# A change to a kernel

A Trainium2 kernel in raw Bass for eight cores. Each change is traced through the code before it is run; then its result is given, and at the end why.

## The inputs

From the reference program:

~~~python
kernel_name = 'mk_adj_preln_d4_adj_r2_cc2d4e'
~~~

The reference program's inputs, by name, type and shape, before any split over the cores:

~~~text
x: float32 [8, 1024, 128]
adj: float32 [8, 1024, 1024]
L0_gnn_eps: float32 [1]
L0_gnn_W1: float32 [128, 256]
L0_gnn_b1: float32 [256]
L0_gnn_W2: float32 [256, 128]
L0_gnn_b2: float32 [128]
L1_gnn_W: float32 [128, 128]
L1_gnn_b: float32 [128]
L2_gnn_W_q: float32 [128, 128]
L2_gnn_W_k: float32 [128, 128]
L2_gnn_W_v: float32 [128, 128]
L2_gnn_W_e: float32 [8, 1]
L2_gnn_W_o: float32 [128, 128]
L3_gnn_W: float32 [4, 128, 128]
L3_gnn_w1: float32 [4, 128]
L3_gnn_b1: float32 [4]
L3_gnn_w2: float32 [4, 128]
L3_gnn_b2: float32 [4]
L3_gnn_alpha: float32 [4]
L3_gnn_bias: float32 [4, 128]
~~~

## The kernel

This version passes the check below. Parts that the changes do not touch are left out, as marked.

~~~python
from contextlib import ExitStack
import numpy as np
import concourse.bass as bass
from concourse import mybir
F32 = mybir.dt.float32
BF16 = mybir.dt.bfloat16
I32 = mybir.dt.int32
ALU = mybir.AluOpType
ACT = mybir.ActivationFunctionType
AX = mybir.AxisListType
P = 128
MASKED = -1.0e30
PENALTY = 1.0e9
LN_EPS = 1e-5
TINY = 1e-20
LEAK = 0.2
def graph_layers(nc, x_in, adj_rows, adj_cols, early_in, late_in, w3_rows_in, out, scratch, shifts, rho_row, sizes):
    _, T, D = x_in.shape
    N = T * P
    C1, H, H3 = sizes["hidden"] // P, sizes["heads"], sizes["gat_heads"]
    HD = D // H
    HALF = 512
    NH = N // HALF
    PARTS = 3
    KS = 6 * HD
    RING = 8
    SCALE = float(HD) ** -0.5
    HT = T // 2
    LN_ACT = T - 2
    WARM = (10, 14, 20, 14, 4, 18, 3)
    assert D == P and NH == 2 and H == 8 and T == 8 and H3 == 4
    uses, count = {}, [0] * 4
    def use(unit, *key):
        uses[key] = (unit, count[unit])
        count[unit] += 1
# ... lines 36 to 48 left out
    DIRECT = 2
    MAX_ORDER = [0, 2, 3, 4, 1, 5, 6, 7]
# ... lines 51 to 56 left out
    FOLDS = 6
# ... lines 58 to 62 left out
    use(3, "pv", 1)
    BLOCKS = [(j, g) for j in range(T) for g in range(2)]
    HG = H // 2
    for j, g in BLOCKS:
        for h in range(HG * g, HG * g + HG):
            use(h % 2, "score", j, h)
    for k in range(NH):
        use(k, "oN", k)
    for k in range(NH):
        use(2 + k, "oT", k)
    for k in range(NH):
        use(k, "wo", k)
    use(2, "hT", 3)
    use(3, "f12")
    use(2, "f2t")
    use(2, "f2b")
    use(2, "ca")
    for t in range(T):
        use((t + 1) % 2, "fts", t)
    use(3, "rho")
    for c in range(T // 2):
        use(3, "base", c)
    for h in range(H3):
        use(h % 2, "acc", h)
    VW = P + 1
    ACC_W = VW + 1
    ACC_PARTS = [(0, 1, 2), (3, 4, 5), (6, 7)]
    with ExitStack() as ctx:
        def sb(name, shape, dt=F32):
            return ctx.enter_context(nc.sbuf_tensor(name, shape, dt))
        def sem(name):
            return ctx.enter_context(nc.semaphore(name))
        U = [ctx.enter_context(nc.psum_tensor(f"U{i}", [P, N], F32)) for i in range(4)]
        fields = {}
        def pack(tensor, widths):
            at = 0
            for name, width in widths.items():
                fields[name] = tensor[:, at:at + width]
                at += width
            assert at == tensor.shape[1]
# ... lines 103 to 111 left out
        bgr, wec, b31c, b32c, alc = (fields[k] for k in ("bg", "we", "b31", "b32", "alpha"))
# ... lines 113 to 127 left out
        val, expo, elu_total = adjN[:, 4, :], adjN[:, 5, :], adjN[:, 6, :]
        adjT = sb("adjT", [P, T, N])
        pm = sb("pm", [P, 2 * 2 * N])
        hb = pm[:, :].rearrange("p (t c) -> p t c", t=T)
# ... lines 132 to 137 left out
        V_END = T * H3 * VW
        vals = s32[:, 0:V_END].rearrange("p (t h d) -> p t h d", t=T, h=H3)
# ... lines 140 to 152 left out
        hT = sb("hT", [P, N])
        tmpT = sb("tmpT", [P, N])
        caT = sb("caT", [P, N])
# ... lines 156 to 158 left out
        RD = len(rd)
# ... lines 160 to 173 left out
        sm3 = sb("sm3", [P, 3, H3])
        f2p, f2x, cb = sm3[:, 0, :], sm3[:, 1, :], sm3[:, 2, :]
        f2top = f2x[0:H3, 0:1]
        r1 = sb("r1", [P, H3, T])
# ... lines 178 to 218 left out
        tile_used = sem("tile_used")
        f2_part = sem("f2_part")
        rho_small = sem("rho_small")
        rho_clipped = sem("rho_clipped")
        rho_out = sem("rho_out")
        rho_in = [sem(f"rho_in{h}") for h in range(H3)]
        decays = sem("decays")
        d_ready = sem("d_ready")
        k_ready = sem("k_ready")
        hb_ready = sem("hb_ready")
        rd_ready = sem("rd_ready")
        mixed = sem("mixed")
        ones_col = sem("ones_col")
        acc_part = sem("acc_part")
        val_ready = sem("val_ready")
        exp_ready = sem("exp_ready")
        elu_done = sem("elu_done")
        block = ctx.enter_context(nc.Block())
        def wait_full(eng, *key):
            u, n = uses[key]
            eng.wait_ge(full[u], n + 1)
            return U[u]
        def wait_free(*key):
            u, n = uses[key]
            nc.tensor.wait_ge(free[u], n + 1)
            return U[u]
        def wait_read(eng, *key):
            u, n = uses[key]
            eng.wait_ge(free[u], n + 2)
        def wait_fold(eng, h, step):
            eng.wait_ge(folded, fold_order.index((h, step)) + 1)
        def apart(eng):
            eng.sem_inc(passed, 1)
        def wait_normalised(eng, i, t):
            if t < LN_ACT:
                eng.wait_ge(h_ready, i * LN_ACT + t + 1)
            else:
                eng.wait_ge(h_rest, i + 1)
        def freed(ins, *key):
            return ins.then_inc(free[uses[key][0]], 1)
        def filled(ins, *key):
            return ins.then_inc(full[uses[key][0]], 1)
        E0 = T * H
        W0 = T * H + T
        def sums_of(h, part):
            u, at = (U[h % 2], (part[0] // 3) * HALF) if part[0] < 6 else (U[2], (h % 2) * HALF)
            return u[:, at:at + len(part) * ACC_W].rearrange("p (t c) -> p t c", c=ACC_W)[:, :, P]
        def acc_of(h, t):
            if t < 6:
                at = (t // 3) * HALF + (t % 3) * ACC_W
                return U[h % 2][:, at:at + VW]
            at = (h % 2) * HALF + (t - 6) * ACC_W
            return U[2][:, at:at + VW]
        @block.sync
        def _(sp):
            for k in range(2):
                c = slice(k * HT, (k + 1) * HT)
                sp.dma_start(xin[:, c, :], x_in[:, c, :]).then_inc(x_loaded[k], 16)
            sp.dma_start(early[:, :], early_in).then_inc(early_loaded, 16)
            for t in range(T):
                sp.dma_start(adjT[:, t, :], adj_cols[t]).then_inc(cols_in[t], 16)
            for t in range(T):
                sp.dma_start(adjN[:, t, :], adj_rows[t]).then_inc(rows_in[t], 16)
            sp.dma_start(late[:, :], late_in).then_inc(late_loaded, 16)
            sp.dma_start(ring[:, 2, :], w3_rows_in).then_inc(w3v_loaded, 16)
            for s in range(2):
                sp.wait_ge(parts_ready, s + 1)
                sp.dma_start(scratch[s].rearrange("k r n -> r k n"), parts[:, s, :, :]).then_inc(parts_out, 16)
            sp.wait_ge(parts_out, 32)
            for s, dst in ((0, qs), (1, ks)):
                src = scratch[s].rearrange("k (h d) n -> k d h n", h=H)
                order = (0, 0, 0, 1, 1, 2) if s == 0 else (0, 1, 2, 0, 1, 0)
                for i, k in enumerate(order):
                    sp.dma_start(dst[i * HD:(i + 1) * HD, :, :], src[k]).then_inc(stacked, 16)
            for c in range(2):
                wait_read(sp, "maxT", c)
                sp.dma_start(shifts[c * 4 * N:(c + 1) * 4 * N].rearrange("(k p) -> k p", p=P), mrow[:, c, :]).then_inc(shift_out, 16)
                sp.wait_ge(shift_out, 16 * c + 16)
                sp.dma_start(qs[KS:KS + 1, 4 * c:4 * c + 4, :].rearrange("a h n -> a (h n)"),
                             shifts[c * 4 * N:(c + 1) * 4 * N].unsqueeze(0)).then_inc(shift_in[c], 16)
            wait_read(sp, "rho")
            sp.dma_start(rho_row.rearrange("(k p) -> k p", p=P), rho_rows).then_inc(rho_out, 16)
            sp.wait_ge(rho_out, 16)
            for h in range(H3):
                sp.dma_start(rho[h], rho_row[h * N:(h + 1) * N].unsqueeze(0).to_broadcast([P, N])).then_inc(rho_in[h], 16)
            for k, part in enumerate(ACC_PARTS):
                c = slice(part[0], part[-1] + 1)
                sp.wait_ge(out_ready, k + 1)
                sp.dma_start(out[:, c, :], elu_total.rearrange("p (t d) -> p t d", t=T)[:, c, :]).then_inc(x_stored, 16)
            sp.wait_ge(x_stored, len(ACC_PARTS) * 16)
        @block.gpsimd
        def _(pool):
            nc.gpsimd.memset(ident[:, :], 0.0).then_inc(setup_pool, 1)
            nc.gpsimd.memset(one, 1.0).then_inc(setup_pool, 1)
            nc.gpsimd.memset(mhalf, -0.5).then_inc(setup_pool, 1)
            nc.gpsimd.memset(minus_one, -1.0).then_inc(setup_pool, 1)
            pool.wait_ge(setup_pool, 4)
            nc.gpsimd.affine_select(out=ident[:, :], in_=ident[:, :], compare_op=ALU.not_equal, fill=1.0,
                                    base=0, pattern=[[-1, P]], channel_multiplier=1).then_inc(setup_pool, 1)
            pool.wait_ge(setup_pool, 5)
            def norm(k, between=None):
                for half in range(2):
                    c = slice(half * HT, half * HT + HT)
                    pool.wait_ge(ln_var, 2 * k + half + 1)
                    nc.gpsimd.tensor_tensor(rstd[:, c], ve[:, c], mhalf[:, c], ALU.pow).then_inc(ln_rstd, 1)
                    if half == 0 and between:
                        between()
            def degree_power(k):
                c = slice(k * HT, (k + 1) * HT)
                pool.wait_ge(deg_ok, k + 1)
                nc.gpsimd.tensor_tensor(dpos[:, c], degc[:, c], mhalf[:, c], ALU.pow).then_inc(deg_power, 1)
# ... lines 330 to 334 left out
            wait_normalised(pool, 0, T - 1)
            nc.gpsimd.tensor_tensor(xin[:, :, :], xin[:, :, :], b2r.unsqueeze(1).to_broadcast([P, T, P]), ALU.add).then_inc(x_based, 1)
            degree_power(0)
            norm(1, between=lambda: degree_power(1))
# ... lines 339 to 347 left out
            for j in range(T):
# ... lines 349 to 352 left out
                apart(pool)
                nc.gpsimd.tensor_scalar(m0[:, :], adjT[:, j, :], 0.0, MASKED, ALU.is_equal, ALU.mult).then_inc(m0_ready, 1)
                pool.wait_ge(m0_ready, j + 1)
                if j >= 2:
# ... lines 357 to 369 left out
            for t in range(T):
                nc.gpsimd.tensor_tensor(hb[:, t, :].rearrange("p (h d) -> p h d", h=H3), b3r,
                                        hN[:, t, :].unsqueeze(1).to_broadcast([P, H3, P]), ALU.add).then_inc(hb_ready, 1)
        @block.scalar
        def _(act):
            def normalise(k, src):
                for t in range(LN_ACT):
                    if t % HT == 0:
                        act.wait_ge(ln_coef, 2 * k + t // HT + 1)
                    nc.scalar.activation(hN[:, t, :], src[:, t, :], ACT.Relu, bias=nm[:, t:t + 1],
                                         scale=rstd[:, t:t + 1]).then_inc(h_ready, 1)
            def to_sbuf(dst, *key):
                u = wait_full(act, *key)
                freed(nc.scalar.activation(dst, u[:, :], ACT.Copy), *key)
            def to_sbuf_halves(dst, *key):
                u = wait_full(act, *key)
                nc.scalar.activation(dst[:, 0:HALF], u[:, 0:HALF], ACT.Copy).then_inc(half_out, 1)
                freed(nc.scalar.activation(dst[:, HALF:N], u[:, HALF:N], ACT.Copy), *key)
            def row_sum(t):
                act.wait_ge(rows_in[t], 16)
                nc.scalar.activation(dump, adjN[:, t, :], ACT.Copy, accum_out=asum[:, t:t + 1]).then_inc(plain_sum, 1)
                act.wait_ge(plain_sum, t + 1)
            def exp_sum(t):
                act.wait_ge(adj_max, t + 1)
                nc.scalar.activation(dump, adjN[:, t, :], ACT.Exp, bias=namax[:, t:t + 1],
                                     accum_out=esum[:, t:t + 1]).then_inc(adj_sum, 1)
                act.wait_ge(adj_sum, t + 1)
            def shift_row(c):
                u = wait_full(act, "maxT", c)
                freed(nc.scalar.activation(mrow[:, c, :], u[0:4 * T, 0:P], ACT.Copy), "maxT", c)
# ... lines 400 to 403 left out
            row_sum(3)
            act.wait_ge(early_loaded, 16)
            for c in range(C1):
                u = wait_full(act, "hid", c)
                freed(nc.scalar.activation(hid[:, c, :], u[:, :], ACT.Relu, bias=b1c[:, c:c + 1]), "hid", c)
            for t in range(HT, T):
# ... lines 410 to 417 left out
            to_sbuf_halves(hT, "hT", 2)
            u = wait_full(act, "q")
            nc.scalar.activation(parts[:, 0, 0, :], u[:, :], ACT.Copy, scale=SCALE)
            freed(nc.scalar.activation(tmpT[:, :], u[:, :], ACT.Copy, scale=SCALE), "q")
            u = wait_full(act, "v")
            freed(nc.scalar.activation(va[:, :, :, 0:HD], u[:, :].rearrange("p (t h d) -> p t h d", t=T, h=H), ACT.Copy), "v")
            for h in range(H):
                if h >= 2:
                    wait_fold(act, h - 2, FOLDS - 1)
                for t in MAX_ORDER:
                    if t >= DIRECT:
# ... lines 429 to 432 left out
            for b, (j, g) in enumerate(BLOCKS):
                for h4 in range(HG):
                    n = b * HG + h4
                    wait_read(act, "score", j, HG * g + h4)
                    nc.scalar.activation(ring[:, n % RING, :], ring[:, n % RING, :], ACT.Exp).then_inc(weights, 1)
            for k in range(NH):
                u = wait_full(act, "pv", 1)
                c = slice(k * HALF, (k + 1) * HALF)
                ins = nc.scalar.activation(hT[:, c], u[:, c], ACT.Copy)
                if k == 0:
                    ins.then_inc(pv_half, 1)
                else:
                    freed(ins, "pv", 1)
            def exp_adj(j):
                act.wait_ge(d_ready, j + 1)
                act.wait_ge(tile_used, E0 + j - RING + 1)
                nc.scalar.activation(ring[:, j, :], adjT[:, j, :], ACT.Exp).then_inc(weights, 1)
            def penalty(j):
                act.wait_ge(weights, E0 + j + 1)
                nc.scalar.activation(adjT[:, j, :], adjT[:, j, :], ACT.Exp, scale=PENALTY).then_inc(k_ready, 1)
            exp_adj(0)
            for k in range(NH):
                u = wait_full(act, "oT", k)
                freed(nc.scalar.activation(hT[:, k * HALF:(k + 1) * HALF], u[:, 0:HALF], ACT.Copy), "oT", k)
            for j in range(1, 4):
# ... lines 458 to 460 left out
            for j in range(4, T):
                exp_adj(j)
            nc.scalar.activation(vals[:, :, :, P], one.unsqueeze(1).to_broadcast([P, T, H3]), ACT.Copy).then_inc(ones_col, 1)
            wait_read(act, "f2b")
            nc.scalar.activation(td[:, :, :], f2m[:, :, :], ACT.Exp)
            nc.scalar.activation(dj[:, :, :], f2m[:, :, :], ACT.Exp, scale=LEAK).then_inc(decays, 1)
            nc.scalar.activation(rhoN[:, :, :].rearrange("p h t -> p t h"), f1x[:, :, :], ACT.Exp, scale=-(1.0 - LEAK)).then_inc(rho_small, 1)
            penalty(0)
            u = wait_full(act, "rho")
            freed(nc.scalar.activation(rho_rows, u[0:H3 * T, 0:P], ACT.Copy), "rho")
            for j in range(1, T):
                penalty(j)
            def scaled_rho(h, j):
                n = h * T + j
                if n >= RD:
                    act.wait_ge(mixed, n - RD + 1)
                else:
                    act.wait_ge(decays, 1)
                if j == 0:
                    act.wait_ge(rho_in[h], 16)
                nc.scalar.activation(rd[n % RD], rho[h], ACT.Copy, scale=dj[:, j, h:h + 1]).then_inc(rd_ready, 1)
            def elu_exp(h):
                act.wait_ge(val_ready, h + 1)
                if h:
                    act.wait_ge(elu_done, h)
                nc.scalar.activation(expo, val, ACT.Exp, bias=minus_one).then_inc(exp_ready, 1)
            for h in range(H3):
                for j in range(T):
                    if h >= 2 and j == 4:
                        elu_exp(h - 2)
                    scaled_rho(h, j)
                    if h == 0 and j == 3:
                        act.wait_ge(tile_used, W0)
                        freed(nc.scalar.activation(caT[:, :], U[2][:, :], ACT.Copy), "ca")
            h = H3 - 1
            elu_exp(h - 1)
            act.wait_ge(elu_done, h)
            for k, part in enumerate(ACC_PARTS):
                c = slice(part[0] * P, (part[-1] + 1) * P)
                act.wait_ge(val_ready, h + 1 + k)
                nc.scalar.activation(expo[:, c], val[:, c], ACT.Exp, bias=minus_one).then_inc(exp_ready, 1)
        @block.tensor
        def _(pe):
            for i in range(4):
                pe.sem_inc(free[i], 1)
            pe.wait_ge(setup_pool, 5)
            def half(ap, i):
                return ap[:, i * HALF:(i + 1) * HALF]
            def halves(u, lhsT, rhs, second=None):
                for i in range(NH):
                    if i and second:
                        second()
                    last = pe.matmul(half(u, i), lhsT, half(rhs, i), start=True, stop=True)
                return last
            def made(*key):
                wait_read(pe, *key)
            def half_made(i):
                pe.wait_ge(half_out, i + 1)
            def aggregate(i, diag):
                u = wait_free("agg", i)
                for m in range(T):
                    if i == 0:
                        pe.wait_ge(cols_in[m], 16)
                    wait_normalised(pe, i, m)
                    for k in range(NH):
                        pe.matmul(half(u, k), hN[:, m, :], half(adjT[:, m, :], k), start=(m == 0), stop=False, skip_group_check=True)
                    last = pe.matmul(u[:, m * P:(m + 1) * P], hN[:, m, :], diag, start=False, stop=(m == T - 1), skip_group_check=True)
                filled(last, "agg", i)
            def features_up(k, *key):
                u = wait_free(*key)
                for t in range(T):
                    if t == HT:
                        keep_clock(WARM[4])
                    wait_normalised(pe, k, t)
                    last = pe.transpose(u[:, t * P:(t + 1) * P], hN[:, t, :], ident[:, :])
                filled(last, *key)
            def keep_clock(count):
                for _ in range(count):
                    pe.matmul(U[3][:, 0:P], ident[:, :], ident[:, :], start=True, stop=True)
            keep_clock(WARM[0])
            pe.wait_ge(setup_dve, 1)
            aggregate(0, identE[:, :])
            half_made(0)
            pe.wait_ge(early_loaded, 16)
            for c in range(C1):
# ... lines 546 to 585 left out
            def turn_shifts(c):
                u = wait_free("maxT", c)
                pe.wait_ge(mneg_ready, c + 1)
                apart(pe)
                filled(pe.transpose(u[0:4 * T, 0:P], mneg[:, 4 * c:4 * c + 4, :].rearrange("p h t -> p (h t)"), ident[:, :]), "maxT", c)
# ... lines 591 to 605 left out
            def attend(b, k):
                j, g = BLOCKS[b]
                pv = U[uses["pv", g][0]]
                if k == 0:
                    pe.wait_ge(weights, (b + 1) * HG)
                for h4 in range(HG):
                    last = pe.matmul(pv[32 * h4:32 * h4 + 32, k * HALF:(k + 1) * HALF], va[:, j, HG * g + h4, :],
                                     half(ring[:, (b * HG + h4) % RING, :], k),
                                     start=(j == 0), stop=(j == T - 1), tile_position=(0, 32 * h4), skip_group_check=True)
                if k == 1:
                    last.then_inc(tile_used, HG)
            pe.wait_ge(stacked, 192)
            pe.wait_ge(ones_row, 1)
            made("v")
            wait_free("pv", 0)
            for b, (j, g) in enumerate(BLOCKS):
                if j == 0:
                    pe.wait_ge(shift_in[g], 16)
                for h4 in range(HG):
# ... lines 625 to 635 left out
                    if b and h4 >= 2:
                        attend(b - 1, h4 - 2)
            pe.wait_ge(tile_used, T * H - HG)
            pe.sem_inc(full[uses["pv", 0][0]], 1)
            attend(len(BLOCKS) - 1, 0)
            attend(len(BLOCKS) - 1, 1)
            pe.wait_ge(tile_used, T * H)
            pe.sem_inc(full[uses["pv", 1][0]], 1)
            for k in range(NH):
# ... lines 645 to 656 left out
                made("oN", k)
                for t in range(HT):
                    last = pe.transpose(u[:, t * P:(t + 1) * P], hN[:, k * HT + t, :], ident[:, :])
                filled(last, "oT", k)
            for k in range(NH):
                u = wait_free("wo", k)
                made("oT", k)
                for t in range(HT):
                    n = k * HT + t
                    last = pe.matmul(u[:, t * P:(t + 1) * P], hT[:, n * P:(n + 1) * P], wT[:, 4, :], start=True, stop=True)
                filled(last, "wo", k)
            keep_clock(WARM[3])
            features_up(3, "hT", 3)
            half_made(3)
            def softmax_adj(j):
                u = wait_free("ca") if j == 0 else U[uses[("ca",)][0]]
                pe.wait_ge(weights, E0 + j + 1)
                for k in range(NH):
                    last = pe.matmul(half(u, k), hN[:, j, :], half(ring[:, j, :], k), start=(j == 0), stop=(j == T - 1),
                                     skip_group_check=True)
                last.then_inc(tile_used, 1)
            def features(t):
                u = wait_free("fts", t)
                filled(pe.matmul(u[:, 0:H3 * P], hT[:, t * P:(t + 1) * P], fields["w3"], start=True, stop=True), "fts", t)
            u = wait_free("f12")
            pe.wait_ge(u12_ready, 1)
            for t in range(T):
                if t == HT:
                    made("hT", 3)
                last = pe.matmul(u[:, t * 2 * H3:(t + 1) * 2 * H3], hT[:, t * P:(t + 1) * P], u12[:, :, :].rearrange("p k h -> p (k h)"),
                                 start=True, stop=True)
            filled(last, "f12")
            features(0)
            u = wait_free("f2t")
            pe.wait_ge(f2_part, 1)
            filled(pe.transpose(u[0:H3, 0:P], f2p, ident[:, :]), "f2t")
            features(1)
            u = wait_free("f2b")
            filled(pe.matmul(u[:, 0:H3], f2top.to_broadcast([H3, P]), ident[0:H3, 0:H3], start=True, stop=True), "f2b")
            for t in range(2, 4):
                softmax_adj(t - 2)
                features(t)
            u = wait_free("rho")
            pe.wait_ge(rho_clipped, 1)
            filled(pe.transpose(u[0:H3 * T, 0:P], rhoN[:, :, :].rearrange("p h t -> p (h t)"), ident[:, :]), "rho")
            for t in range(4, T):
                features(t)
                softmax_adj(t - 2)
            softmax_adj(T - 2)
            softmax_adj(T - 1)
            def base(c):
                u = wait_free("base", c)
                made("ca")
                pe.wait_ge(w3a_ready, 1)
                for i in range(2):
                    t = 2 * c + i
                    last = pe.matmul(half(u, i), caT[:, t * P:(t + 1) * P], w3a, start=True, stop=True)
                filled(last, "base", c)
            def weigh(h, j, t):
                return pe.matmul(acc_of(h, t), ring[:, j, t * P:(t + 1) * P], vals[:, j, h, :],
                                 start=(j == 0 and t in (0, 3, 6)), stop=(j == T - 1), skip_group_check=True)
            LAST_J = 5
            pe.wait_ge(ones_col, 1)
            for h in range(H3):
                wait_free("acc", h)
                for j in range(LAST_J if h == H3 - 1 else T):
                    pe.wait_ge(mixed, h * T + j + 1)
                    for t in range(T):
                        if j == 0 and t == 6:
                            if h < 2:
                                made("ca")
                            else:
                                pe.wait_ge(val_ready, h - 1)
                        last = weigh(h, j, t)
                    last.then_inc(tile_used, 1)
                    if h == 0 and j >= 4:
                        base(j - 4)
            pe.wait_ge(mixed, H3 * T)
            for part in ACC_PARTS:
                for j in range(LAST_J, T):
                    for t in part:
                        last = weigh(H3 - 1, j, t)
                last.then_inc(acc_part, 1)
        @block.vector
        def _(dve):
            V = nc.vector
            steps = [0]
            def own(ins):
                steps[0] += 1
                ins.then_inc(own_dve, 1)
                dve.wait_ge(own_dve, steps[0])
            def own_freed(ins, *key):
                freed(ins, *key)
                wait_read(dve, *key)
            def layer_norm(i, src, ready=None, with_degree=False):
                def coefficients(k):
                    c = slice(k * HT, k * HT + HT)
                    dve.wait_ge(ln_rstd, 2 * i + k + 1)
                    if with_degree:
                        dve.wait_ge(deg_power, k + 1)
                        own(V.tensor_tensor(dinv[:, c], deg[:, c], dpos[:, c], ALU.mult))
                        own(V.tensor_tensor(rstd[:, c], rstd[:, c], dinv[:, c], ALU.mult))
                    V.scalar_tensor_tensor(nm[:, c], mv[:, c, 0], -1.0, rstd[:, c], ALU.mult, ALU.mult).then_inc(ln_coef, 1)
                for k in range(2):
                    if ready:
                        ready(k)
                    if k:
                        coefficients(k - 1)
                    for t in range(k * HT, k * HT + HT):
                        last = V.bn_stats(st[:, t, :], src[:, t, :])
                    own(last)
                    apart(dve)
                    for t in range(k * HT, k * HT + HT):
                        last = V.bn_aggr(mv[:, t, :], st[:, t, :])
                    own(last)
                    c = slice(k * HT, k * HT + HT)
                    V.tensor_scalar(ve[:, c], mv[:, c, 1], LN_EPS, None, ALU.add).then_inc(ln_var, 1)
                coefficients(1)
                dve.wait_ge(ln_coef, 2 * i + 2)
                for t in range(LN_ACT, T):
                    ins = V.tensor_scalar(hN[:, t, :], src[:, t, :], rstd[:, t:t + 1], nm[:, t:t + 1], ALU.mult, ALU.add)
                own(ins)
                V.tensor_scalar(hN[:, LN_ACT:T, :], hN[:, LN_ACT:T, :], 0.0, None, ALU.max).then_inc(h_rest, 1)
            def half_nodes(u):
                return u[:, 0:HALF].rearrange("p (t d) -> p t d", t=HT)
            def set_diagonal(k):
                dve.wait_ge(x_loaded[k], 16)
                if k:
                    dve.wait_ge(early_loaded, 16)
                    dve.wait_ge(setup_pool, 5)
                    own(V.tensor_scalar(oneE, epsc, 1.0, None, ALU.add))
                    V.tensor_scalar(identE[:, :], ident[:, :], oneE, None, ALU.mult).then_inc(setup_dve, 1)
            layer_norm(0, xin, ready=set_diagonal)
            own(V.tensor_copy(identB[:, :], ident[:, :]))
            own(V.tensor_reduce(headm[:, :], ident[:, :].rearrange("p (h d) -> p h d", h=H), AX.X, ALU.add))
            def degrees(k):
                c = slice(k * HT, (k + 1) * HT)
                dve.wait_ge(plain_sum, (k + 1) * HT)
                own(V.tensor_scalar(deg[:, c], asum[:, c], 1.0, None, ALU.add))
                V.tensor_scalar(degc[:, c], deg[:, c], 1e-30, None, ALU.max).then_inc(deg_ok, 1)
                own(V.tensor_scalar(deg[:, c], deg[:, c], 0.0, None, ALU.is_gt))
            for t in range(T):
                dve.wait_ge(rows_in[t], 16)
                own(V.tensor_reduce(amax[:, t:t + 1], adjN[:, t, :], AX.X, ALU.max))
                V.tensor_scalar(namax[:, t:t + 1], amax[:, t:t + 1], -1.0, None, ALU.mult).then_inc(adj_max, 1)
                if t == T - 3:
                    degrees(0)
            def add_mlp(k):
                u = wait_full(dve, "mlp", k)
                c = slice(k * HT, (k + 1) * HT)
                own_freed(V.tensor_tensor(x[:, c, :], xin[:, c, :], half_nodes(u), ALU.add), "mlp", k)
                if k:
                    degrees(1)
# ... lines 810 to 833 left out
            def add_lin1(k):
                c = slice(k * HT, (k + 1) * HT)
                u = wait_full(dve, "lin1", k)
                for t in range(HT):
                    n = k * HT + t
                    ins = V.scalar_tensor_tensor(hN[:, n, :], u[:, t * P:(t + 1) * P], dinv[:, n:n + 1], bgr, ALU.mult, ALU.add)
                own_freed(ins, "lin1", k)
                own(V.scalar_tensor_tensor(x[:, c, :], hN[:, c, :], 0.0, x[:, c, :], ALU.max, ALU.add))
# ... lines 842 to 845 left out
            def head_keys(*heads):
                for h in heads:
                    V.tensor_scalar(kh[h], parts[:, 1, 0, :], headm[:, h:h + 1], None, ALU.mult).then_inc(k_head, 1)
# ... lines 849 to 851 left out
            def fold(h, step):
# ... lines 853 to 861 left out
                else:
                    ins = V.tensor_tensor(f[:, :, 0:width], f[:, :, 0:width], f[:, :, width:2 * width], ALU.max)
                ins.then_inc(folded, 1)
            def direct_max(h, t):
                u = wait_full(dve, "max", h, t)
                apart(dve)
                freed(V.tensor_tensor_reduce(u[:, :], u[:, :], maskN[t], 1.0, 3.0 * MASKED, ALU.add, ALU.max,
                                             mx[:, h, t:t + 1]), "max", h, t)
            def shifts_of(c):
                wait_fold(dve, 4 * c + 3, FOLDS - 1)
                wait_read(dve, "max", 4 * c + 3, DIRECT - 1)
                g = slice(4 * c, 4 * c + 4)
                own(V.tensor_tensor(mneg[:, g, :], wpos[:, g].unsqueeze(2).to_broadcast([P, 4, T]),
                                    amax.unsqueeze(1).to_broadcast([P, 4, T]), ALU.mult))
                own(V.tensor_tensor(mneg[:, g, :], mneg[:, g, :], mx[:, g, :], ALU.add))
                V.tensor_scalar(mneg[:, g, :], mneg[:, g, :], -1.0, None, ALU.mult).then_inc(mneg_ready, 1)
            for h in range(H):
                direct_max(h, 0)
# ... lines 880 to 899 left out
            def pm_done(j):
                wait_read(dve, "score", j, H - 2)
                wait_read(dve, "score", j, H - 1)
                dve.sem_inc(pm_used, 1)
            for b, (j, g) in enumerate(BLOCKS):
                dve.wait_ge(pm_ready, j + 1)
                for h in range(HG * g, HG * g + HG):
                    n = b * HG + h % HG
                    u = wait_full(dve, "score", j, h)
                    if n >= RING:
                        dve.wait_ge(tile_used, n - RING + 1)
                    ins = V.scalar_tensor_tensor(ring[:, n % RING, :], pm[:, bass.ds(sign[h] + (j % 2) * 2 * N, N)],
                                                 wabs[:, h:h + 1], u[:, :], ALU.mult, ALU.add)
# ... lines 913 to 917 left out
            freed(V.tensor_copy(tmpT[:, :], u[:, :]), "pv", 0)
            V.tensor_tensor(w3a.rearrange("p (h n) -> p h n", h=H3), w3, oma.unsqueeze(2).to_broadcast([P, H3, P]), ALU.mult).then_inc(w3a_ready, 1)
            for k in range(NH):
                u = wait_full(dve, "oN", k)
                o4 = u[:, :].rearrange("p (g t h d) -> p g t h d", g=2, t=HT, h=4)
                own(V.reciprocal(rden[:, :, :, :], o4[:, :, :, :, HD]))
                for g in range(2):
                    ins = V.tensor_tensor(hN[:, k * HT:(k + 1) * HT, g * 4 * HD:(g + 1) * 4 * HD].rearrange("p t (h d) -> p t h d", h=4),
                                          o4[:, g, :, :, 0:HD], rden[:, g, :, :].unsqueeze(3).to_broadcast([P, HT, 4, HD]), ALU.mult)
                own_freed(ins, "oN", k)
            def add_wo(k):
                u = wait_full(dve, "wo", k)
                c = slice(k * HT, (k + 1) * HT)
                own_freed(V.tensor_tensor(x[:, c, :], x[:, c, :], half_nodes(u), ALU.add), "wo", k)
            layer_norm(3, x, ready=add_wo)
            def features(t):
                u = wait_full(dve, "fts", t)
                freed(V.tensor_copy(vals[:, t, :, 0:P], u[:, 0:H3 * P].rearrange("p (h d) -> p h d", h=H3)), "fts", t)
            u = wait_full(dve, "f12")
            f12 = u[:, 0:T * 2 * H3].rearrange("p (t k h) -> p t k h", t=T, k=2)
            own(V.tensor_tensor(f2m[:, :, :], f12[:, :, 1, :], b32c.unsqueeze(1).to_broadcast([P, T, H3]), ALU.add))
            V.tensor_reduce(f2p, f2m[:, :, :].rearrange("p t h -> p h t"), AX.X, ALU.max).then_inc(f2_part, 1)
            features(0)
            u = wait_full(dve, "f2t")
            freed(V.tensor_reduce(f2top, u[0:H3, 0:P], AX.X, ALU.max), "f2t")
            features(1)
            u = wait_full(dve, "f2b")
            top = u[:, 0:H3]
            own(V.tensor_tensor(cb, b31c, top, ALU.add))
            own_freed(V.tensor_tensor(f1x[:, :, :], f12[:, :, 0, :], cb.unsqueeze(1).to_broadcast([P, T, H3]), ALU.add), "f12")
            own_freed(V.tensor_tensor(f2m[:, :, :], f2m[:, :, :], top.unsqueeze(1).to_broadcast([P, T, H3]), ALU.subtract), "f2b")
            features(2)
            dve.wait_ge(rho_small, 1)
            V.tensor_scalar(rhoN[:, :, :], rhoN[:, :, :], 1.0, None, ALU.min).then_inc(rho_clipped, 1)
            for t in range(3, T):
                features(t)
            own(V.tensor_scalar(x[:, :, :], x[:, :, :], 1.0, None, ALU.subtract))
            def base(c):
                u = wait_full(dve, "base", c)
                dve.wait_ge(hb_ready, 2 * c + 2)
                for i in range(2):
                    t = 2 * c + i
                    ins = V.scalar_tensor_tensor(hb[:, t, :], u[:, i * HALF:(i + 1) * HALF], re[:, t:t + 1], hb[:, t, :], ALU.mult, ALU.add)
                freed(ins, "base", c)
            x_of = x[:, :, :].rearrange("p t d -> p (t d)")
            def normalise_part(h, part):
                t0, n = part[0], len(part)
                own(V.reciprocal(r1[:, h, t0:t0 + n], sums_of(h, part)))
                own(V.tensor_scalar(r1[:, h, t0:t0 + n], r1[:, h, t0:t0 + n], alc[:, h:h + 1], None, ALU.mult))
                for t in part:
                    ins = V.scalar_tensor_tensor(val[:, t * P:(t + 1) * P], acc_of(h, t)[:, 0:P], r1[:, h, t:t + 1],
                                                 hb[:, t, h * P:(h + 1) * P], ALU.mult, ALU.add)
                return ins
            def elu(h):
                dve.wait_ge(exp_ready, h + 1)
                own(V.scalar_tensor_tensor(expo, expo, 1.0, val, ALU.min, ALU.max))
                V.scalar_tensor_tensor(x_of, expo, 1.0 / H3, x_of, ALU.mult, ALU.add).then_inc(elu_done, 1)
            for h in range(H3):
                for j in range(T):
                    n = h * T + j
                    if h == 0:
                        dve.wait_ge(k_ready, j + 1)
                    dve.wait_ge(rd_ready, n + 1)
                    dve.wait_ge(tile_used, W0 + n - RING + 1)
                    V.scalar_tensor_tensor(ring[:, j, :], rd[n % RD], td[:, j, h:h + 1], adjT[:, j, :],
                                           ALU.max, ALU.mult).then_inc(mixed, 1)
                    if h == 1 and j >= 4:
                        base(j - 4)
                    if h >= 2 and j == 3:
                        elu(h - 2)
                if h:
                    dve.wait_ge(tile_used, W0 + h * T)
                    normalise_part(h - 1, ACC_PARTS[0])
                    freed(normalise_part(h - 1, ACC_PARTS[1]), "acc", h - 1)
                    normalise_part(h - 1, ACC_PARTS[2]).then_inc(val_ready, 1)
            h = H3 - 1
            elu(h - 1)
            dve.wait_ge(elu_done, h)
            for k, part in enumerate(ACC_PARTS):
                dve.wait_ge(acc_part, k + 1)
                normalise_part(h, part).then_inc(val_ready, 1)
                c = slice(part[0] * P, (part[-1] + 1) * P)
                dve.wait_ge(exp_ready, h + 1 + k)
                own(V.scalar_tensor_tensor(expo[:, c], expo[:, c], 1.0, val[:, c], ALU.min, ALU.max))
                V.scalar_tensor_tensor(elu_total[:, c], expo[:, c], 1.0 / H3, x_of[:, c], ALU.mult, ALU.add).then_inc(out_ready, 1)
def kernel(**inputs):
    import numpy as _np
    import concourse.bacc as _bacc
    from concourse import mybir as _mybir
    from concourse.bass_utils import run_bass_kernel_spmd as _run
    a = {name: _np.asarray(value) for name, value in inputs.items()}
    graphs, nodes, width = a["x"].shape
    tiles = nodes // P
    def by_rows(w):
        return w.reshape(-1, P, w.shape[-1]).transpose(1, 0, 2).reshape(P, -1)
    def same(v):
        return _np.broadcast_to(v.reshape(1, -1), (P, v.size))
    early = {"w1": a["L0_gnn_W1"], "w2": by_rows(a["L0_gnn_W2"]), "b1": a["L0_gnn_b1"].reshape(-1, P).T,
             "b2": same(a["L0_gnn_b2"]), "eps": same(a["L0_gnn_eps"])}
    squares = [a[n] for n in ("L1_gnn_W", "L2_gnn_W_q", "L2_gnn_W_k", "L2_gnn_W_v", "L2_gnn_W_o")]
    late = {"wT": _np.concatenate([w.T for w in squares], axis=1), "w3": by_rows(a["L3_gnn_W"].reshape(-1, width)),
            "b3": same(a["L3_gnn_bias"]), "bg": same(a["L1_gnn_b"]), "we": same(a["L2_gnn_W_e"]),
            "b31": same(a["L3_gnn_b1"]), "b32": same(a["L3_gnn_b2"]), "alpha": same(a["L3_gnn_alpha"])}
    shared = {
        "early": _np.ascontiguousarray(_np.concatenate(list(early.values()), axis=1)),
        "late": _np.ascontiguousarray(_np.concatenate(list(late.values()), axis=1)),
        "w3_rows": _np.ascontiguousarray(_np.concatenate([same(a["L3_gnn_w1"]), same(a["L3_gnn_w2"])], axis=1)),
    }
    sizes = {"hidden": a["L0_gnn_W1"].shape[1], "heads": a["L2_gnn_W_e"].shape[0], "gat_heads": a["L3_gnn_W"].shape[0],
             "early": {k: v.shape[1] for k, v in early.items()}, "late": {k: v.shape[1] for k, v in late.items()}}
    per_graph = []
    for g in range(graphs):
        per_graph.append({
            "x_tiles": _np.ascontiguousarray(a["x"][g].reshape(tiles, P, width).transpose(1, 0, 2)),
            "adj_rows": _np.ascontiguousarray(a["adj"][g].reshape(tiles, P, nodes)),
            "adj_cols": _np.ascontiguousarray(a["adj"][g].T.reshape(tiles, P, nodes)),
            **shared})
    nc = _bacc.Bacc("TRN2", target_bir_lowering=False, num_devices=1)
    given = {name: nc.dram_tensor(name, v.shape, _mybir.dt.from_np(v.dtype), kind="ExternalInput").ap() for name, v in per_graph[0].items()}
    out = nc.dram_tensor("out_x", (P, tiles, width), _mybir.dt.float32, kind="ExternalOutput").ap()
    scratch = nc.dram_tensor("scratch_qk_parts", (2, 3, width, nodes), _mybir.dt.bfloat16, kind="Internal").ap()
    shifts = nc.dram_tensor("scratch_shifts", (sizes["heads"] * nodes,), _mybir.dt.bfloat16, kind="Internal").ap()
    rho_row = nc.dram_tensor("scratch_rho", (sizes["gat_heads"] * nodes,), _mybir.dt.float32, kind="Internal").ap()
    graph_layers(nc, given["x_tiles"], given["adj_rows"], given["adj_cols"], given["early"], given["late"], given["w3_rows"],
                 out, scratch, shifts, rho_row, sizes)
    r = _run(nc, per_graph, core_ids=list(range(graphs)))
    return _np.stack([r.results[g]["out_x"].transpose(1, 0, 2).reshape(nodes, width) for g in range(graphs)])
~~~

## The check

Each version is built for the chip and then run in the instruction-level simulator with its race detector on. The run must end, and the outputs must be finite and agree with the reference within bounds. A version can fail by a data race, a semaphore race, a deadlock, NaN or inf, wrong values, a read of memory that it has not written, or a refusal by the build. The simulator fills memory that was never written with NaN and refuses most reads of bytes that still belong to an earlier tile.

## Change 1, to the kernel above

~~~diff
--- before.py
+++ after.py
@@ -72,16 +72,18 @@
         use(2 + k, "oT", k)
     for k in range(NH):
         use(k, "wo", k)
-    use(2, "hT", 3)
+    use(0, "hT", 3)
+    use(2, "ca")
     use(3, "f12")
-    use(2, "f2t")
-    use(2, "f2b")
-    use(2, "ca")
-    for t in range(T):
+    use(1, "fts", 0)
+    use(0, "fts", 1)
+    use(1, "f2t")
+    use(0, "f2b")
+    for t in range(2, T):
         use((t + 1) % 2, "fts", t)
     use(3, "rho")
     for c in range(T // 2):
-        use(3, "base", c)
+        use(3 - 2 * (c % 2), "base", c)
     for h in range(H3):
         use(h % 2, "acc", h)
     VW = P + 1
@@ -230,6 +232,8 @@
         mixed = sem("mixed")
         ones_col = sem("ones_col")
         acc_part = sem("acc_part")
+        sums_ready = sem("sums_ready")
+        scaled = sem("scaled")
         val_ready = sem("val_ready")
         exp_ready = sem("exp_ready")
         elu_done = sem("elu_done")
@@ -300,6 +304,8 @@
             sp.dma_start(rho_row.rearrange("(k p) -> k p", p=P), rho_rows).then_inc(rho_out, 16)
             sp.wait_ge(rho_out, 16)
             for h in range(H3):
+                if h == 1:
+                    sp.wait_ge(rho_in[0], 16)
                 sp.dma_start(rho[h], rho_row[h * N:(h + 1) * N].unsqueeze(0).to_broadcast([P, N])).then_inc(rho_in[h], 16)
             for k, part in enumerate(ACC_PARTS):
                 c = slice(part[0], part[-1] + 1)
@@ -484,14 +490,24 @@
                 if h:
                     act.wait_ge(elu_done, h)
                 nc.scalar.activation(expo, val, ACT.Exp, bias=minus_one).then_inc(exp_ready, 1)
+            def scaled_sums(h):
+                act.wait_ge(sums_ready, h + 1)
+                if h:
+                    act.wait_ge(elu_done, h)
+                for t in range(T):
+                    ins = nc.scalar.activation(val[:, t * P:(t + 1) * P], acc_of(h, t)[:, 0:P], ACT.Copy, scale=r1[:, h, t:t + 1])
+                    if t == 5:
+                        freed(ins, "acc", h)
+                ins.then_inc(scaled, 1)
+            act.wait_ge(tile_used, W0)
+            freed(nc.scalar.activation(caT[:, :], U[2][:, :], ACT.Copy), "ca")
             for h in range(H3):
                 for j in range(T):
                     if h >= 2 and j == 4:
                         elu_exp(h - 2)
                     scaled_rho(h, j)
-                    if h == 0 and j == 3:
-                        act.wait_ge(tile_used, W0)
-                        freed(nc.scalar.activation(caT[:, :], U[2][:, :], ACT.Copy), "ca")
+                if h:
+                    scaled_sums(h - 1)
             h = H3 - 1
             elu_exp(h - 1)
             act.wait_ge(elu_done, h)
@@ -526,11 +542,11 @@
                         pe.matmul(half(u, k), hN[:, m, :], half(adjT[:, m, :], k), start=(m == 0), stop=False, skip_group_check=True)
                     last = pe.matmul(u[:, m * P:(m + 1) * P], hN[:, m, :], diag, start=False, stop=(m == T - 1), skip_group_check=True)
                 filled(last, "agg", i)
-            def features_up(k, *key):
+            def features_up(k, *key, between=lambda: keep_clock(WARM[4])):
                 u = wait_free(*key)
                 for t in range(T):
                     if t == HT:
-                        keep_clock(WARM[4])
+                        between()
                     wait_normalised(pe, k, t)
                     last = pe.transpose(u[:, t * P:(t + 1) * P], hN[:, t, :], ident[:, :])
                 filled(last, *key)
@@ -666,8 +682,6 @@
                     last = pe.matmul(u[:, t * P:(t + 1) * P], hT[:, n * P:(n + 1) * P], wT[:, 4, :], start=True, stop=True)
                 filled(last, "wo", k)
             keep_clock(WARM[3])
-            features_up(3, "hT", 3)
-            half_made(3)
             def softmax_adj(j):
                 u = wait_free("ca") if j == 0 else U[uses[("ca",)][0]]
                 pe.wait_ge(weights, E0 + j + 1)
@@ -678,6 +692,9 @@
             def features(t):
                 u = wait_free("fts", t)
                 filled(pe.matmul(u[:, 0:H3 * P], hT[:, t * P:(t + 1) * P], fields["w3"], start=True, stop=True), "fts", t)
+            features_up(3, "hT", 3, between=lambda: softmax_adj(0))
+            softmax_adj(1)
+            half_made(3)
             u = wait_free("f12")
             pe.wait_ge(u12_ready, 1)
             for t in range(T):
@@ -687,23 +704,24 @@
                                  start=True, stop=True)
             filled(last, "f12")
             features(0)
+            features(1)
             u = wait_free("f2t")
             pe.wait_ge(f2_part, 1)
             filled(pe.transpose(u[0:H3, 0:P], f2p, ident[:, :]), "f2t")
-            features(1)
+            softmax_adj(2)
             u = wait_free("f2b")
             filled(pe.matmul(u[:, 0:H3], f2top.to_broadcast([H3, P]), ident[0:H3, 0:H3], start=True, stop=True), "f2b")
-            for t in range(2, 4):
-                softmax_adj(t - 2)
-                features(t)
+            features(2)
+            softmax_adj(3)
             u = wait_free("rho")
             pe.wait_ge(rho_clipped, 1)
             filled(pe.transpose(u[0:H3 * T, 0:P], rhoN[:, :, :].rearrange("p h t -> p (h t)"), ident[:, :]), "rho")
-            for t in range(4, T):
+            for j in range(4, T):
+                softmax_adj(j)
+                if j < 6:
+                    features(j - 1)
+            for t in range(5, T):
                 features(t)
-                softmax_adj(t - 2)
-            softmax_adj(T - 2)
-            softmax_adj(T - 1)
             def base(c):
                 u = wait_free("base", c)
                 made("ca")
@@ -717,6 +735,8 @@
                                  start=(j == 0 and t in (0, 3, 6)), stop=(j == T - 1), skip_group_check=True)
             LAST_J = 5
             pe.wait_ge(ones_col, 1)
+            for c in range(T // 2):
+                base(c)
             for h in range(H3):
                 wait_free("acc", h)
                 for j in range(LAST_J if h == H3 - 1 else T):
@@ -726,11 +746,9 @@
                             if h < 2:
                                 made("ca")
                             else:
-                                pe.wait_ge(val_ready, h - 1)
+                                pe.wait_ge(scaled, h - 1)
                         last = weigh(h, j, t)
                     last.then_inc(tile_used, 1)
-                    if h == 0 and j >= 4:
-                        base(j - 4)
             pe.wait_ge(mixed, H3 * T)
             for part in ACC_PARTS:
                 for j in range(LAST_J, T):
@@ -932,24 +950,24 @@
             layer_norm(3, x, ready=add_wo)
             def features(t):
                 u = wait_full(dve, "fts", t)
-                freed(V.tensor_copy(vals[:, t, :, 0:P], u[:, 0:H3 * P].rearrange("p (h d) -> p h d", h=H3)), "fts", t)
+                freed(V.tensor_tensor(vals[:, t, :, 0:P], u[:, 0:H3 * P].rearrange("p (h d) -> p h d", h=H3),
+                                      alc.unsqueeze(2).to_broadcast([P, H3, P]), ALU.mult), "fts", t)
             u = wait_full(dve, "f12")
             f12 = u[:, 0:T * 2 * H3].rearrange("p (t k h) -> p t k h", t=T, k=2)
             own(V.tensor_tensor(f2m[:, :, :], f12[:, :, 1, :], b32c.unsqueeze(1).to_broadcast([P, T, H3]), ALU.add))
             V.tensor_reduce(f2p, f2m[:, :, :].rearrange("p t h -> p h t"), AX.X, ALU.max).then_inc(f2_part, 1)
             features(0)
+            features(1)
             u = wait_full(dve, "f2t")
             freed(V.tensor_reduce(f2top, u[0:H3, 0:P], AX.X, ALU.max), "f2t")
-            features(1)
             u = wait_full(dve, "f2b")
             top = u[:, 0:H3]
             own(V.tensor_tensor(cb, b31c, top, ALU.add))
             own_freed(V.tensor_tensor(f1x[:, :, :], f12[:, :, 0, :], cb.unsqueeze(1).to_broadcast([P, T, H3]), ALU.add), "f12")
             own_freed(V.tensor_tensor(f2m[:, :, :], f2m[:, :, :], top.unsqueeze(1).to_broadcast([P, T, H3]), ALU.subtract), "f2b")
-            features(2)
             dve.wait_ge(rho_small, 1)
             V.tensor_scalar(rhoN[:, :, :], rhoN[:, :, :], 1.0, None, ALU.min).then_inc(rho_clipped, 1)
-            for t in range(3, T):
+            for t in range(2, T):
                 features(t)
             own(V.tensor_scalar(x[:, :, :], x[:, :, :], 1.0, None, ALU.subtract))
             def base(c):
@@ -960,14 +978,19 @@
                     ins = V.scalar_tensor_tensor(hb[:, t, :], u[:, i * HALF:(i + 1) * HALF], re[:, t:t + 1], hb[:, t, :], ALU.mult, ALU.add)
                 freed(ins, "base", c)
             x_of = x[:, :, :].rearrange("p t d -> p (t d)")
+            def invert(h, part):
+                t0, n = part[0], len(part)
+                return V.reciprocal(r1[:, h, t0:t0 + n], sums_of(h, part))
             def normalise_part(h, part):
-                t0, n = part[0], len(part)
-                own(V.reciprocal(r1[:, h, t0:t0 + n], sums_of(h, part)))
-                own(V.tensor_scalar(r1[:, h, t0:t0 + n], r1[:, h, t0:t0 + n], alc[:, h:h + 1], None, ALU.mult))
+                own(invert(h, part))
                 for t in part:
                     ins = V.scalar_tensor_tensor(val[:, t * P:(t + 1) * P], acc_of(h, t)[:, 0:P], r1[:, h, t:t + 1],
                                                  hb[:, t, h * P:(h + 1) * P], ALU.mult, ALU.add)
                 return ins
+            def add_rest(h):
+                dve.wait_ge(scaled, h + 1)
+                V.tensor_tensor(val.rearrange("p (t d) -> p t d", t=T), val.rearrange("p (t d) -> p t d", t=T),
+                                hb[:, :, h * P:(h + 1) * P], ALU.add).then_inc(val_ready, 1)
             def elu(h):
                 dve.wait_ge(exp_ready, h + 1)
                 own(V.scalar_tensor_tensor(expo, expo, 1.0, val, ALU.min, ALU.max))
@@ -981,25 +1004,32 @@
                     dve.wait_ge(tile_used, W0 + n - RING + 1)
                     V.scalar_tensor_tensor(ring[:, j, :], rd[n % RD], td[:, j, h:h + 1], adjT[:, j, :],
                                            ALU.max, ALU.mult).then_inc(mixed, 1)
-                    if h == 1 and j >= 4:
-                        base(j - 4)
-                    if h >= 2 and j == 3:
+                    if h == 0 and 1 <= j <= 4:
+                        base(j - 1)
+                    if h >= 2 and j == 2:
+                        add_rest(h - 2)
+                    if h >= 2 and j == 5:
                         elu(h - 2)
                 if h:
                     dve.wait_ge(tile_used, W0 + h * T)
-                    normalise_part(h - 1, ACC_PARTS[0])
-                    freed(normalise_part(h - 1, ACC_PARTS[1]), "acc", h - 1)
-                    normalise_part(h - 1, ACC_PARTS[2]).then_inc(val_ready, 1)
+                    for part in ACC_PARTS:
+                        ins = invert(h - 1, part)
+                    ins.then_inc(sums_ready, 1)
             h = H3 - 1
+            add_rest(h - 1)
             elu(h - 1)
             dve.wait_ge(elu_done, h)
-            for k, part in enumerate(ACC_PARTS):
-                dve.wait_ge(acc_part, k + 1)
-                normalise_part(h, part).then_inc(val_ready, 1)
+            def finish(k, part):
                 c = slice(part[0] * P, (part[-1] + 1) * P)
                 dve.wait_ge(exp_ready, h + 1 + k)
                 own(V.scalar_tensor_tensor(expo[:, c], expo[:, c], 1.0, val[:, c], ALU.min, ALU.max))
                 V.scalar_tensor_tensor(elu_total[:, c], expo[:, c], 1.0 / H3, x_of[:, c], ALU.mult, ALU.add).then_inc(out_ready, 1)
+            for k, part in enumerate(ACC_PARTS):
+                dve.wait_ge(acc_part, k + 1)
+                normalise_part(h, part).then_inc(val_ready, 1)
+                if k:
+                    finish(k - 1, ACC_PARTS[k - 1])
+            finish(k, part)
 def kernel(**inputs):
     import numpy as _np
     import concourse.bacc as _bacc
~~~

### Trace

1. The diff, hunk by hunk.
 - Use table: `hT 3` moves from unit 2 to unit 0. `ca` stays on unit 2, directly after `oT 0`. `f2t` goes to unit 1 and `f2b` to unit 0; `fts 0` and `fts 1` stay on units 1 and 0, now ahead of them. `base` alternates between units 3 and 1.
 - Semaphores `sums_ready` and `scaled` are added.
 - SP: the `rho` broadcast for h=1 waits for `rho_in[0]`.
 - ACT: `scaled_sums` is added, and the `caT` copy moves ahead of the head loop.
 - PE: `features_up` gets `between`; `softmax_adj`, `features` and `base` are reordered; `weigh` at t=6 waits on `scaled`.
 - DVE: alpha is folded into `vals`; `features(1)` comes before the `f2t` reduction; `base` moves to h=0; `invert`, `add_rest` and `finish` are new.

2. Use counts against PE issue order. Unit 0 reads `wo 0`, `hT 3`, `fts 1`, `f2b`, `fts 3, 5, 7`, `acc 0`, `acc 2`. Unit 1 reads `wo 1`, `fts 0`, `f2t`, `fts 2, 4, 6`, `base 1`, `base 3`, `acc 1`, `acc 3`. Unit 3 reads `oT 1`, `f12`, `rho`, `base 0`, `base 2`. PE issues `hT 3`, `f12`, `features(0)`, `features(1)`, `f2t`, `f2b`, `features(2)`, `rho`, then `features(3)` (j=4), `features(4)` (j=5), 5, 6, 7, then `base` 0 to 3. Each unit's order agrees with its count, so no bank is granted to the wrong user.

3. Does `softmax_adj(0)` inside `features_up` read unready data? It needs `hN[:, 0, :]`, and `wait_normalised` for t=0..3 has already passed. `weights >= E0 + 1` comes from `exp_adj(0)`, which ACT issues before the `oT` copies. U[2] is free once ACT frees `oT 0`. `softmax_adj(1)` needs `exp_adj(1)`. The ACT lines in that j loop are partly left out, but `hT 3` is already filled by then, so a copy of it there could proceed whichever side of `exp_adj(1)` it stands on.

4. The `f2` chain, where units changed. `f2top` is SBUF: `f2top = f2x[0:H3, 0:1]`. Its writer is DVE: `freed(V.tensor_reduce(f2top, u[0:H3, 0:P], AX.X, ALU.max), "f2t")`. Its reader is PE: `pe.matmul(u[:, 0:H3], f2top.to_broadcast([H3, P]), ...)`. What makes PE wait for that write?
 - Before: `f2t` and `f2b` were consecutive on unit 2. If `f2t` had index n, `wait_free("f2b")` asked for `free[2] >= n + 2`, which only the increment on the reduction supplied. The bank wait therefore also ordered the SBUF read.
 - After: on unit 0 let `hT 3` be k, `fts 1` k+1 and `f2b` k+2. `wait_free("f2b")` asks for `free[0] >= k + 3`, supplied by the `tensor_tensor` of DVE `features(1)`. The reduction increments `free[1]` instead.

5. Could `features(1)` on DVE imply the reduction anyway? The new DVE order is `features(0)`, `features(1)`, then `wait_full(dve, "f2t")` and the reduction. The increment PE needs comes before the reduction, so it says nothing about it.

6. Does another PE wait between the `f2t` transpose and the `f2b` matmul cover it? The only code between is `softmax_adj(2)`, which waits `weights >= E0 + 3`. That increment is on ACT's `exp_adj(2)`, whose printed waits are `d_ready` and a `tile_used` value of E0-5. `wait_free("ca")` applies only at j=0. The first PE wait that does need the reduction is `wait_free("fts", 2)` on unit 1, inside `features(2)`, after the `f2b` matmul. There is no `made("f2t")`. The RAW edge on `f2top` is gone.

7. Is time enough? The two 512-column matmuls of `softmax_adj(2)` probably outlast a 128-element reduction, so the value read may well be correct. The engines run in parallel and order only through semaphores, as the Trainium skill's architecture overview states, so that delay orders nothing. A race detector sees a DVE write and a PE read of the same SBUF bytes with no path between them. Without the delay, PE would read unwritten bytes.

8. The remaining `f2` and `rho` waits. `fts 2` on unit 1 waits for `f2t` freed; `fts 3` on unit 0 waits for `f2b` freed. `rho` waits for `rho_clipped`, which follows `rho_small` and ACT's `wait_read(act, "f2b")`. PE has already issued `f2b` by then, so no cycle forms.

9. `base` ahead of the heads. PE `base(0)` needs `made("ca")`; ACT's copy waits `tile_used >= W0`, reached after `softmax_adj(7)`, which PE issued earlier. `base(2)` needs DVE `base(0)`, run at h=0, j=1. There DVE's ring wait is `W0 + 1 - 8 + 1`, below W0, and `rd_ready` follows from ACT after `caT`. `base(3)` frees unit 1 at j=4, before `acc 1` starts.

10. `scaled_sums`. At the end of h=1, DVE waits `tile_used >= W0 + 8`, inverts three parts and raises `sums_ready`. ACT then reads `acc_of(0, t)`, frees `acc 0` at t=5 and raises `scaled` at t=7. PE's h=2 waits for `acc 0` and, at t=6, for `scaled >= 1`. Meanwhile PE's head 1 uses U[1] and the second bank of U[2], so the banks differ from those ACT reads.

11. `val` and `expo`. `add_rest(0)` (h=2, j=2) waits for `scaled >= 1`. `elu_exp(0)` on ACT (j=4) waits for `val_ready >= 1`, and `elu(0)` (j=5) waits for `exp_ready >= 1`. `scaled_sums(1)` overwrites `val` only after `elu_done >= 1`. The last trip runs `scaled_sums(2)`, `add_rest(2)`, `elu_exp(2)`, `elu(2)`, then `val_ready` 4 to 6 for the three parts. The counts meet.

12. Values: alpha multiplies only columns `0:P` of `vals`. Column P stays one, so sums are unscaled and each product carries alpha once.

13. Weighing. Units, counts, head pipeline and values hold on the printed lines. The one fault is the lost ordering of `f2top`, present on every schedule because no semaphore path exists. An unwritten read would need PE to win the timing, which `softmax_adj(2)` makes unlikely. The forecast is a reported data race between the DVE reduction into `f2top` and the PE `f2b` matmul.

Verdict before the run: it fails with a data race (chance of passing: 4 in 100).

### Result

The version failed with a data race.

~~~text
RaceCondition: Single-core race (core 0)
READ(sm3) without proper synchronization with prior op WRITE(sm3) which is DVE instruction #330, but this READ is only synchronized with DVE instructions through #329.
Prior Instruction I-2960 : DVE TensorReduce wait:S[full1]>=57 out=[dt.float32@sm3_set+4:[[12, 4], [1, 1]]] in=[dt.float32@U1_set:[[1024, 4], [1, 128]]] op=AluOpType.max axis=AxisListType.X  update:S[free1]++1
Current Instruction I-1764 :  PE Matmult wait:S[free0]>=58 out=[dt.float32@U0_set:[[1024, 128], [1, 4]]] in=[dt.float32@ident_set:[[128, 4], [1, 4]], dt.float32@sm3_set+4:[[12, 4], [0, 128]]] start_tensor_calc=True stop_tensor_calc=True tile_size=(32, 128) tile_position=(0, 0)  update:S[full0]++1
~~~

## Trying a fix

Step 4 found this fault. The message's write is the DVE reduction into `f2top` (#330), which raises `free[1]`; the reading PE matmul waits only for `free[0] >= 58`, supplied by DVE `features(1)`, matching #329. A repair must make PE wait for `f2t`'s release before `f2b`.

~~~diff
--- before.py
+++ after.py
@@ -711,4 +711,5 @@
             softmax_adj(2)
             u = wait_free("f2b")
+            made("f2t")
             filled(pe.matmul(u[:, 0:H3], f2top.to_broadcast([H3, P]), ident[0:H3, 0:H3], start=True, stop=True), "f2b")
             features(2)
~~~

`made("f2t")` waits for `free[1] >= 58`, which only the reduction's increment reaches, so its write precedes the matmul's read. DVE needs only the already issued `f2t` transpose for it, so no cycle forms. The next increment of `free[1]` comes from `fts 2`, later on the same engine. No use count changes. The remaining risk is a fault behind this one, in the early `base` calls or in `scaled_sums`, where left-out lines matter; the printed counts there hold. Chance of passing: 88 in 100.

The patched version passed the check.

The pass confirms that the wait on `f2t`'s release closes the reported race and that no further fault shows in the simulator; the patched version was not run on a chip. The patch cures the fault. It adds only the order that the matmul needs, and keeps the new units and the new PE order. It gives up only the unordered start of the `f2b` matmul.

## Why change 1 failed

A wait on a PSUM unit's `free` count orders an SBUF read only if the increment it needs is on the SBUF write itself or on an instruction ordered after it. Before the change `f2t` and `f2b` were consecutive uses of unit 2, which gave this. The rule comes from the code, and from the Trainium skill's architecture overview: engines synchronise only through semaphores. A chip is exposed too, since PE could read stale or unwritten `f2top`.

The trace in hindsight. The forecast was right and by the right cause. Step 4 decided it, step 5 excluded `features(1)` and step 6 excluded `softmax_adj(2)`. Recounted, `free[2] >= n + 2` before, `free[0] >= k + 3` after, and E0 - 5 for `exp_adj(2)` all hold. Step 7's timing remark was a guess, not run. It left out that DVE `features(1)` releases the `f2b` matmul and may end after `softmax_adj(2)`; then those matmuls give the reduction no head start. Its last sentence is also too firm: without the delay PE could, not would, read unwritten bytes. Step 3 and the `exp_adj(2)` part of step 6 rested partly on the left-out ACT loop. The pass of the patched version supports steps 8 to 12 in the simulator.

To carry over. When PSUM uses are moved to other units, list each SBUF value whose write and read were ordered only because consecutive uses shared a unit's `free` count, and check that a wait on the writer's own increment, or on a later one ordered after it, remains.
